# A change to a kernel

A Trainium2 kernel in raw Bass. Each change is traced through the code before it is run; then its result is given, and at the end why.

## The reference

~~~python
import numpy as np
import jax
import jax.numpy as jnp
def _softmax(x, axis=-1):
    return jax.nn.softmax(x, axis=axis)
def _gelu(x):
    return jax.nn.gelu(x, approximate=True)
def _silu(x):
    return jax.nn.silu(x)
def _sigmoid(x):
    return jax.nn.sigmoid(x)
def _layernorm(x, axis=-1, eps=1e-05):
    m = jnp.mean(x, axis=axis, keepdims=True)
    v = jnp.var(x, axis=axis, keepdims=True)
    return (x - m) / jnp.sqrt(v + eps)
def _scatter_add(tgt, idx, src, axis=0):
    return tgt.at[idx].add(src)
def _segment_sum(src, seg, n):
    return jax.ops.segment_sum(src, seg, n)
kernel_name = 'mk_rec_standalone_d1_rec_r8_078547'
def setup_inputs(seed: int=0):
    np.random.seed(seed)
    _w = jnp.asarray
    def _rec_inputs():
        import jax
        import jax.numpy as jnp
        _rk = jax.random.key(seed)
        r_inputs = -4.11716e-05 + 1 * jax.random.normal(jax.random.fold_in(_rk, 1), (2048, 64, 256), jnp.float32)
        return r_inputs
    r_inputs = _rec_inputs()
    def _L0_rec_setup():
        import jax, jax.numpy as jnp
        import numpy as np
        B, N, D = (1024, 64, 256)
        key = jax.random.key(seed)
        inputs = jax.random.normal(key, (B, N, D), dtype=jnp.float32)
        return {'inputs': inputs}
    _L0_rec_all = _L0_rec_setup()
    _L0_rec_in = {k: v for k, v in _L0_rec_all.items() if k in ()}
    del _L0_rec_all
    return {'r_inputs': r_inputs}
def reference(r_inputs):
    import jax
    import jax.numpy as jnp
    def _L0_rec_ref(inputs):
        import jax, jax.numpy as jnp
        import numpy as np
        B, N, D = (1024, 64, 256)
        Z = jnp.einsum('bnd,bmd->bnm', inputs, inputs)
        n = inputs.shape[1]
        li, lj = jnp.tril_indices(n, k=-1)
        return Z[:, li, lj]
    y = _L0_rec_ref(r_inputs)
    return y
_drawn_inputs = setup_inputs
def setup_inputs(seed=0):
    import zlib
    import numpy as np
    out = dict(_drawn_inputs(seed))
    spreads = {}
    factors = {}
    for name, (base, spread) in spreads.items():
        noise = np.random.default_rng([zlib.crc32(name.encode()), seed]).standard_normal(out[name].shape)
        drawn = base * np.exp(spread * noise) if base else spread * noise
        out[name] = jnp.asarray(drawn.astype(out[name].dtype))
    for name, factor in factors.items():
        out[name] = (out[name] * factor).astype(out[name].dtype)
    return out
~~~

## The kernel

This version passes the check below.

~~~python
from contextlib import ExitStack
import concourse.bass as bass
from concourse import mybir
F32 = mybir.dt.float32
PARTS = 128
HALF = PARTS // 2
BLOCK = 32
QUADRANTS = PARTS // BLOCK
SIDES = 2
def first_column(i):
    return i * (i - 1) // 2
def gram_lower_triangle(nc: bass.Bass, x: bass.AP, y: bass.AP):
    BATCHES, ROWS, DIM = x.shape
    PACKED = y.shape[1]
    JOINED = ROWS // BLOCK
    CHUNKS = DIM // BLOCK
    SLOTS = 2
    TILE = QUADRANTS * SIDES * SLOTS
    TILES = BATCHES // TILE
    PER_SIDE = QUADRANTS * SLOTS
    IN_RING = 8
    RING = 3
    BANKS = 4
    ARRAY_TILES = QUADRANTS * SIDES
    BEFORE_LOOP = TILES % RING
    LATE_CHUNK = CHUNKS - 2
    GROUP_TILES = 8
    GROUP = GROUP_TILES * TILE
    GROUPS = TILES // GROUP_TILES
    KEPT = GROUP // SIDES
    RUNS = KEPT // BLOCK
    PIECES = 4
    PIECE = ROWS // PIECES
    PIECE_LAG = GROUP_TILES + 2
    STORE_LAG = PIECE_LAG + 2 * PIECES + 2 + IN_RING
    x_pairs = x.rearrange("b (i r) d -> (b i) (r d)", r=JOINED)
    with ExitStack() as stack:
        def sbuf(name, shape):
            return stack.enter_context(nc.sbuf_tensor(name, shape, F32))
        def semaphore(name):
            return stack.enter_context(nc.semaphore(name))
        x_in = sbuf("x_in", [PARTS, IN_RING, SIDES * SLOTS, JOINED * DIM])
        x_turned = sbuf("x_turned", [PARTS, RING, SIDES * SLOTS, CHUNKS, ROWS])
        products = sbuf("products", [PARTS, 2, ROWS, KEPT])
        row_halves = sbuf("row_halves", [PARTS, ROWS, RUNS, BLOCK])
        packed_rows = sbuf("packed_rows", [PARTS, 2, RUNS, PACKED])
        banks = [stack.enter_context(nc.psum_tensor(f"slot_banks{s}", [PARTS, BANKS, 8, ROWS], F32))
                 for s in range(SLOTS)]
        loaded = [semaphore(f"loaded{k}") for k in range(IN_RING)]
        turned = [semaphore(f"turned{j}") for j in range(RING)]
        multiplied = [semaphore(f"slot_multiplied{s}") for s in range(SLOTS)]
        kept = [[semaphore(f"kept{j}_{s}") for s in range(SLOTS)] for j in range(RING)]
        rows_turned = semaphore("rows_turned")
        packed_home = semaphore("packed_home")
        packed_across = semaphore("packed_across")
        stored = [semaphore(f"stored{b}") for b in range(2)]
        block = stack.enter_context(nc.Block())
        turned_ahead = [RING if j >= BEFORE_LOOP else 0 for j in range(RING)]
        kept_ahead = [(turned_ahead[j], RING if j + 1 >= BEFORE_LOOP else 0) for j in range(RING)]
        def turned_value(t):
            return turned_ahead[t % RING] + (t // RING + 1) * RING
        def kept_value(t, slot):
            return kept_ahead[t % RING][slot] + (t // RING + 1) * RING
        @block.sync
        def _(sync):
            def load(t):
                k = t % IN_RING
                if t >= IN_RING:
                    sync.wait_ge(turned[(t - IN_RING) % RING], turned_value(t - IN_RING))
                sync.dma_start(x_in[:, k], x_pairs[t * TILE * BLOCK:(t + 1) * TILE * BLOCK].rearrange(
                    "(k p) e -> p k e", p=PARTS)).then_inc(loaded[k], 16)
            def store(group):
                buffer = group % 2
                sync.wait_ge(packed_home, (group + 1) * PIECES)
                sync.wait_ge(packed_across, (group + 1) * (PIECES // 2))
                for run in range(RUNS):
                    first = group * GROUP + run * BLOCK * SIDES
                    rows = y[first:first + BLOCK * SIDES].rearrange("(t s u) c -> s t u c", s=SIDES, u=PER_SIDE)
                    for side in range(SIDES):
                        sync.dma_start(rows[side], packed_rows[side * HALF:side * HALF + BLOCK, buffer, run]).then_inc(
                            stored[buffer], 16)
            for t in range(TILES):
                load(t)
                group, behind = divmod(t - STORE_LAG, GROUP_TILES)
                if group >= 0 and behind == 0:
                    store(group)
            for group in range((TILES - 1 - STORE_LAG) // GROUP_TILES + 1, GROUPS):
                store(group)
            for b in range(2):
                sync.wait_ge(stored[b], (GROUPS - b + 1) // 2 * SIDES * RUNS * 16)
        @block.gpsimd
        def _(pool):
            for j in range(RING):
                if turned_ahead[j]:
                    pool.sem_inc(turned[j], turned_ahead[j])
                for slot in range(SLOTS):
                    if kept_ahead[j][slot]:
                        pool.sem_inc(kept[j][slot], kept_ahead[j][slot])
            for group in range(GROUPS):
                buffer = group % 2
                if group >= 2:
                    pool.wait_ge(stored[buffer], group // 2 * SIDES * RUNS * 16)
                for piece in range(PIECES // 2, PIECES):
                    pool.wait_ge(rows_turned, group * PIECES + piece + 1)
                    for i in range(max(BLOCK + 1, piece * PIECE), (piece + 1) * PIECE):
                        for side in range(SIDES):
                            first = side * HALF
                            last = nc.gpsimd.tensor_copy(
                                packed_rows[first:first + BLOCK, buffer, :,
                                            first_column(i) + BLOCK:first_column(i) + i],
                                row_halves[first + BLOCK:first + HALF, i, :, 0:i - BLOCK])
                    last.then_inc(packed_across, 1)
        @block.vector
        def _(dve):
            def turn(t):
                k, j = t % IN_RING, t % RING
                dve.wait_ge(loaded[k], (t // IN_RING + 1) * 16)
                if t >= RING:
                    dve.wait_ge(multiplied[SLOTS - 1], (t - RING + 1) * ARRAY_TILES)
                nc.vector.transpose(
                    x_turned[:, j].rearrange("p k c (i r) -> p k r c i", r=JOINED),
                    x_in[:, k].rearrange("p k (r c d) -> p k r c d", r=JOINED, c=CHUNKS)).then_inc(turned[j], RING)
            def turn_rows(group, piece):
                rows = slice(piece * PIECE, (piece + 1) * PIECE)
                if piece == 0:
                    last = (group + 1) * GROUP_TILES - 1
                    dve.wait_ge(kept[last % RING][SLOTS - 1], kept_value(last, SLOTS - 1))
                if group > 0:
                    dve.wait_ge(packed_home, (group - 1) * PIECES + piece + 1)
                    if piece >= PIECES // 2:
                        dve.wait_ge(packed_across, (group - 1) * (PIECES // 2) + piece - PIECES // 2 + 1)
                nc.vector.transpose(
                    row_halves[:, rows].rearrange("p i h j -> p (i h) j"),
                    products[:, group % 2, rows, :].rearrange("p i (h q) -> p (i h) q", q=BLOCK)).then_inc(
                    rows_turned, 1)
            for t in range(TILES):
                turn(t)
                group, behind = divmod(t - PIECE_LAG, GROUP_TILES)
                if group >= 0 and behind % 2 == 0:
                    turn_rows(group, behind // 2)
            for n in range((TILES - 1 - PIECE_LAG) // 2 + 1, GROUPS * PIECES):
                turn_rows(n // PIECES, n % PIECES)
        @block.tensor
        def _(pe):
            def multiply(j, step, first_of_all=False):
                pe.wait_ge(turned[j], step)
                for slot in range(SLOTS):
                    if slot > 0 and not first_of_all:
                        pe.wait_ge(kept[(j - 1) % RING][slot], step)
                    for c in range(CHUNKS):
                        if slot == SLOTS - 1 and c == LATE_CHUNK:
                            pe.wait_ge(kept[j][0], step)
                        for g in range(QUADRANTS):
                            for side in range(SIDES):
                                rows = x_turned[g * BLOCK:(g + 1) * BLOCK, j, side * SLOTS + slot, c, :]
                                done = nc.tensor.matmul(
                                    banks[slot][side * HALF:(side + 1) * HALF, g, 0, :], rows, rows,
                                    start=c == 0, stop=c == CHUNKS - 1)
                                if c == CHUNKS - 1:
                                    done.then_inc(multiplied[slot], 1)
            for t in range(BEFORE_LOOP):
                multiply(t, RING, first_of_all=t == 0)
            laps = TILES // RING
            with pe.Fori(2 * RING, (laps + 2) * RING, RING) as step:
                for n in range(RING):
                    multiply((BEFORE_LOOP + n) % RING, step)
        @block.scalar
        def _(act):
            def keep(t, slot):
                group, in_group = divmod(t, GROUP_TILES)
                if group >= 2 and in_group == 0 and slot == 0:
                    act.wait_ge(rows_turned, (group - 1) * PIECES)
                act.wait_ge(multiplied[slot], (t + 1) * ARRAY_TILES)
                first = in_group * PER_SIDE + slot * QUADRANTS
                nc.scalar.copy(products[:, group % 2, :, first:first + QUADRANTS],
                               banks[slot][:, :, 0, :].rearrange("p g i -> p i g")).then_inc(kept[t % RING][slot], RING)
            def pack(n, quarter):
                group, piece = divmod(n, PIECES)
                buffer = group % 2
                if piece == 0 and quarter == 0 and group >= 2:
                    act.wait_ge(stored[buffer], group // 2 * SIDES * RUNS * 16)
                if quarter == 0:
                    act.wait_ge(rows_turned, n + 1)
                first = piece * PIECE + quarter * (PIECE // 4)
                for i in range(max(1, first), first + PIECE // 4):
                    at = first_column(i)
                    if i < BLOCK:
                        last = nc.scalar.copy(packed_rows[:, buffer, :, at:at + i], row_halves[:, i, :, 0:i])
                    elif i % 2 == 0:
                        two = packed_rows[:, buffer, :, at:at + 2 * i].rearrange("p h (w c) -> p h w c", w=2)
                        last = nc.scalar.copy(two[:, :, :, 0:BLOCK],
                                              row_halves[:, i:i + 2].rearrange("p w h j -> p h w j"))
                if quarter == 3:
                    last.then_inc(packed_home, 1)
            behind = 0
            for t in range(TILES):
                for slot in range(SLOTS):
                    keep(t, slot)
                    if 2 * t + slot > 2 * PIECE_LAG:
                        pack(behind // 4, behind % 4)
                        behind += 1
            for n in range(behind, GROUPS * PIECES * 4):
                pack(n // 4, n % 4)
def kernel(r_inputs):
    import numpy as np
    from concourse import bacc
    from concourse.bass_utils import run_bass_kernel_spmd
    x = np.ascontiguousarray(r_inputs)
    batches, rows, _ = x.shape
    nc = bacc.Bacc("TRN2", target_bir_lowering=False, num_devices=1)
    x_dram = nc.dram_tensor("x_dram", x.shape, F32, kind="ExternalInput").ap()
    y_dram = nc.dram_tensor("y_dram", (batches, rows * (rows - 1) // 2), F32, kind="ExternalOutput").ap()
    gram_lower_triangle(nc, x_dram, y_dram)
    result = run_bass_kernel_spmd(nc, [{"x_dram": x}], core_ids=[0])
    return result.results[0]["y_dram"]
~~~

## The check

Each version is built for the chip and then run in the instruction-level simulator with its race detector on. The run must end, and the outputs must be finite and agree with the reference within bounds. A version can fail by a data race, a semaphore race, a deadlock, NaN or inf, wrong values, a read of memory that it has not written, or a refusal by the build. The simulator fills memory that was never written with NaN and refuses most reads of bytes that still belong to an earlier tile.

## Change 1, to the kernel above

~~~diff
--- before.py
+++ after.py
@@ -15,24 +15,32 @@
     JOINED = ROWS // BLOCK
     CHUNKS = DIM // BLOCK
     SLOTS = 2
-    TILE = QUADRANTS * SIDES * SLOTS
+    PER_SIDE = QUADRANTS * SLOTS
+    TILE = SIDES * PER_SIDE
     TILES = BATCHES // TILE
-    PER_SIDE = QUADRANTS * SLOTS
     IN_RING = 8
-    RING = 3
+    APART = range(2, 5)
+    ARRAY_TILES = QUADRANTS * SIDES
+    LAP = 3
+    LAPS = -(-TILES // LAP)
+    BLANK = LAPS * LAP - TILES
+    SETS = 2
+    SET_SLOTS = LAP * SLOTS // SETS
     BANKS = 4
-    ARRAY_TILES = QUADRANTS * SIDES
-    BEFORE_LOOP = TILES % RING
-    LATE_CHUNK = CHUNKS - 2
     GROUP_TILES = 8
+    GROUP_SLOTS = GROUP_TILES * SLOTS
     GROUP = GROUP_TILES * TILE
     GROUPS = TILES // GROUP_TILES
     KEPT = GROUP // SIDES
     RUNS = KEPT // BLOCK
+    KEPT_RING = 3
     PIECES = 4
+    LONG_PIECES = PIECES // 2
     PIECE = ROWS // PIECES
-    PIECE_LAG = GROUP_TILES + 2
-    STORE_LAG = PIECE_LAG + 2 * PIECES + 2 + IN_RING
+    PIECE_LAG = GROUP_TILES + 3
+    PACK_LAG = 2 * PIECE_LAG + 1
+    STORE_LAG = PIECE_LAG + 2 * PIECES + 3 + IN_RING
+    STORES = SIDES * 16
     x_pairs = x.rearrange("b (i r) d -> (b i) (r d)", r=JOINED)
     with ExitStack() as stack:
         def sbuf(name, shape):
@@ -40,167 +48,209 @@
         def semaphore(name):
             return stack.enter_context(nc.semaphore(name))
         x_in = sbuf("x_in", [PARTS, IN_RING, SIDES * SLOTS, JOINED * DIM])
-        x_turned = sbuf("x_turned", [PARTS, RING, SIDES * SLOTS, CHUNKS, ROWS])
-        products = sbuf("products", [PARTS, 2, ROWS, KEPT])
+        x_turned = sbuf("x_turned", [PARTS, LAP, SIDES * SLOTS, CHUNKS, ROWS])
+        products = sbuf("products", [PARTS, KEPT_RING, ROWS, KEPT])
         row_halves = sbuf("row_halves", [PARTS, ROWS, RUNS, BLOCK])
         packed_rows = sbuf("packed_rows", [PARTS, 2, RUNS, PACKED])
-        banks = [stack.enter_context(nc.psum_tensor(f"slot_banks{s}", [PARTS, BANKS, 8, ROWS], F32))
-                 for s in range(SLOTS)]
+        bank_sets = [stack.enter_context(nc.psum_tensor(f"bank_set{s}", [PARTS, BANKS, 8, ROWS], F32))
+                     for s in range(SETS)]
         loaded = [semaphore(f"loaded{k}") for k in range(IN_RING)]
-        turned = [semaphore(f"turned{j}") for j in range(RING)]
-        multiplied = [semaphore(f"slot_multiplied{s}") for s in range(SLOTS)]
-        kept = [[semaphore(f"kept{j}_{s}") for s in range(SLOTS)] for j in range(RING)]
+        turned = [semaphore(f"turned{j}") for j in range(LAP)]
+        kept = [semaphore(f"set_kept{s}") for s in range(SETS)]
+        tile_multiplied = [semaphore(f"tile_multiplied{j}") for j in range(LAP)]
+        half_multiplied = semaphore("half_multiplied")
         rows_turned = semaphore("rows_turned")
         packed_home = semaphore("packed_home")
         packed_across = semaphore("packed_across")
+        last_carried = semaphore("last_carried")
+        last_packed = semaphore("last_packed")
         stored = [semaphore(f"stored{b}") for b in range(2)]
         block = stack.enter_context(nc.Block())
-        turned_ahead = [RING if j >= BEFORE_LOOP else 0 for j in range(RING)]
-        kept_ahead = [(turned_ahead[j], RING if j + 1 >= BEFORE_LOOP else 0) for j in range(RING)]
-        def turned_value(t):
-            return turned_ahead[t % RING] + (t // RING + 1) * RING
-        def kept_value(t, slot):
-            return kept_ahead[t % RING][slot] + (t // RING + 1) * RING
+        def place(t):
+            return divmod(t + BLANK, LAP)
+        def piece_rows(piece):
+            return slice(ROWS - (piece + 1) * PIECE, ROWS - piece * PIECE)
+        def wait_packed_free(engine, group):
+            if group >= 2:
+                engine.wait_ge(stored[group % 2], group // 2 * STORES)
+        def pack_short(copy, group, i):
+            at = first_column(i)
+            return copy(packed_rows[:, group % 2, :, at:at + i], row_halves[:, i, :, 0:i])
+        def pack_long_pair(copy, group, i):
+            at = first_column(i)
+            two = packed_rows[:, group % 2, :, at:at + 2 * i].rearrange("p h (w c) -> p h w c", w=2)
+            return copy(two[:, :, :, 0:BLOCK], row_halves[:, i:i + 2].rearrange("p w h j -> p h w j"))
+        def carry_across(copy, group, i, side):
+            first, at = side * HALF, first_column(i)
+            return copy(packed_rows[first:first + BLOCK, group % 2, :, at + BLOCK:at + i],
+                        row_halves[first + BLOCK:first + HALF, i, :, 0:i - BLOCK])
         @block.sync
         def _(sync):
             def load(t):
                 k = t % IN_RING
                 if t >= IN_RING:
-                    sync.wait_ge(turned[(t - IN_RING) % RING], turned_value(t - IN_RING))
-                sync.dma_start(x_in[:, k], x_pairs[t * TILE * BLOCK:(t + 1) * TILE * BLOCK].rearrange(
-                    "(k p) e -> p k e", p=PARTS)).then_inc(loaded[k], 16)
-            def store(group):
-                buffer = group % 2
+                    lap, j = place(t - IN_RING)
+                    sync.wait_ge(turned[j], (lap + 1) * LAP)
+                elif t in APART:
+                    sync.wait_ge(loaded[t - 1], SIDES * 16)
+                group, in_group = divmod(t, GROUP_TILES)
+                for side in range(SIDES):
+                    first = (group * GROUP + side * KEPT + in_group * PER_SIDE) * BLOCK
+                    sync.dma_start(x_in[:, k, side * SLOTS:(side + 1) * SLOTS],
+                                   x_pairs[first:first + PER_SIDE * BLOCK].rearrange("(k p) e -> p k e", p=PARTS)
+                                   ).then_inc(loaded[k], 16)
+            def store(group, columns):
+                for side in range(SIDES):
+                    first = group * GROUP + side * KEPT
+                    sync.dma_start(y[first:first + KEPT, columns].rearrange("(h q) c -> q h c", q=BLOCK),
+                                   packed_rows[side * HALF:side * HALF + BLOCK, group % 2, :, columns]).then_inc(
+                        stored[group % 2], 16)
+            def store_whole(group):
                 sync.wait_ge(packed_home, (group + 1) * PIECES)
-                sync.wait_ge(packed_across, (group + 1) * (PIECES // 2))
-                for run in range(RUNS):
-                    first = group * GROUP + run * BLOCK * SIDES
-                    rows = y[first:first + BLOCK * SIDES].rearrange("(t s u) c -> s t u c", s=SIDES, u=PER_SIDE)
-                    for side in range(SIDES):
-                        sync.dma_start(rows[side], packed_rows[side * HALF:side * HALF + BLOCK, buffer, run]).then_inc(
-                            stored[buffer], 16)
+                sync.wait_ge(packed_across, (group + 1) * LONG_PIECES)
+                store(group, slice(0, PACKED))
             for t in range(TILES):
                 load(t)
                 group, behind = divmod(t - STORE_LAG, GROUP_TILES)
                 if group >= 0 and behind == 0:
-                    store(group)
-            for group in range((TILES - 1 - STORE_LAG) // GROUP_TILES + 1, GROUPS):
-                store(group)
+                    store_whole(group)
+            for group in range((TILES - 1 - STORE_LAG) // GROUP_TILES + 1, GROUPS - 1):
+                store_whole(group)
+            group, long_rows = GROUPS - 1, first_column(BLOCK)
+            sync.wait_ge(packed_home, group * PIECES + LONG_PIECES)
+            sync.wait_ge(packed_across, (group + 1) * LONG_PIECES)
+            sync.wait_ge(last_carried, 1)
+            store(group, slice(long_rows, PACKED))
+            sync.wait_ge(packed_home, GROUPS * PIECES - 1)
+            sync.wait_ge(last_packed, 1)
+            store(group, slice(0, long_rows))
             for b in range(2):
-                sync.wait_ge(stored[b], (GROUPS - b + 1) // 2 * SIDES * RUNS * 16)
+                groups = (GROUPS - b + 1) // 2
+                sync.wait_ge(stored[b], (groups + (1 if group % 2 == b else 0)) * STORES)
         @block.gpsimd
         def _(pool):
-            for j in range(RING):
-                if turned_ahead[j]:
-                    pool.sem_inc(turned[j], turned_ahead[j])
-                for slot in range(SLOTS):
-                    if kept_ahead[j][slot]:
-                        pool.sem_inc(kept[j][slot], kept_ahead[j][slot])
+            pool.sem_inc(kept[1], LAP)
             for group in range(GROUPS):
-                buffer = group % 2
-                if group >= 2:
-                    pool.wait_ge(stored[buffer], group // 2 * SIDES * RUNS * 16)
-                for piece in range(PIECES // 2, PIECES):
+                last_group = group == GROUPS - 1
+                wait_packed_free(pool, group)
+                for piece in range(LONG_PIECES):
                     pool.wait_ge(rows_turned, group * PIECES + piece + 1)
-                    for i in range(max(BLOCK + 1, piece * PIECE), (piece + 1) * PIECE):
-                        for side in range(SIDES):
-                            first = side * HALF
-                            last = nc.gpsimd.tensor_copy(
-                                packed_rows[first:first + BLOCK, buffer, :,
-                                            first_column(i) + BLOCK:first_column(i) + i],
-                                row_halves[first + BLOCK:first + HALF, i, :, 0:i - BLOCK])
+                    rows = piece_rows(piece)
+                    for i in range(max(BLOCK + 1, rows.start), rows.stop):
+                        for side in range(1 if last_group else SIDES):
+                            last = carry_across(nc.gpsimd.tensor_copy, group, i, side)
                     last.then_inc(packed_across, 1)
+            pool.wait_ge(packed_across, GROUPS * LONG_PIECES)
+            pool.wait_ge(rows_turned, GROUPS * PIECES)
+            rows = piece_rows(PIECES - 1)
+            for i in range(1, rows.stop):
+                last = pack_short(nc.gpsimd.tensor_copy, GROUPS - 1, i)
+            last.then_inc(last_packed, 1)
         @block.vector
         def _(dve):
             def turn(t):
-                k, j = t % IN_RING, t % RING
-                dve.wait_ge(loaded[k], (t // IN_RING + 1) * 16)
-                if t >= RING:
-                    dve.wait_ge(multiplied[SLOTS - 1], (t - RING + 1) * ARRAY_TILES)
+                k, (lap, j) = t % IN_RING, place(t)
+                dve.wait_ge(loaded[k], (t // IN_RING + 1) * (SIDES * 16))
+                if lap > 0:
+                    dve.wait_ge(tile_multiplied[j], lap * ARRAY_TILES)
                 nc.vector.transpose(
                     x_turned[:, j].rearrange("p k c (i r) -> p k r c i", r=JOINED),
-                    x_in[:, k].rearrange("p k (r c d) -> p k r c d", r=JOINED, c=CHUNKS)).then_inc(turned[j], RING)
-            def turn_rows(group, piece):
-                rows = slice(piece * PIECE, (piece + 1) * PIECE)
+                    x_in[:, k].rearrange("p k (r c d) -> p k r c d", r=JOINED, c=CHUNKS)).then_inc(turned[j], LAP)
+            def turn_rows(n):
+                group, piece = divmod(n, PIECES)
+                rows = piece_rows(piece)
                 if piece == 0:
-                    last = (group + 1) * GROUP_TILES - 1
-                    dve.wait_ge(kept[last % RING][SLOTS - 1], kept_value(last, SLOTS - 1))
+                    lap, s = divmod(((group + 1) * GROUP_SLOTS - 1 + BLANK * SLOTS) // SET_SLOTS, SETS)
+                    dve.wait_ge(kept[s], (lap + 1 + s) * LAP)
                 if group > 0:
-                    dve.wait_ge(packed_home, (group - 1) * PIECES + piece + 1)
-                    if piece >= PIECES // 2:
-                        dve.wait_ge(packed_across, (group - 1) * (PIECES // 2) + piece - PIECES // 2 + 1)
+                    dve.wait_ge(packed_home, n - PIECES + 1)
+                    if piece < LONG_PIECES:
+                        dve.wait_ge(packed_across, (group - 1) * LONG_PIECES + piece + 1)
                 nc.vector.transpose(
                     row_halves[:, rows].rearrange("p i h j -> p (i h) j"),
-                    products[:, group % 2, rows, :].rearrange("p i (h q) -> p (i h) q", q=BLOCK)).then_inc(
+                    products[:, group % KEPT_RING, rows, :].rearrange("p i (h q) -> p (i h) q", q=BLOCK)).then_inc(
                     rows_turned, 1)
+            for j in range(BLANK):
+                nc.vector.memset(x_turned[:, j], 0.0).then_inc(turned[j], LAP)
+            turned_rows = 0
             for t in range(TILES):
                 turn(t)
-                group, behind = divmod(t - PIECE_LAG, GROUP_TILES)
-                if group >= 0 and behind % 2 == 0:
-                    turn_rows(group, behind // 2)
-            for n in range((TILES - 1 - PIECE_LAG) // 2 + 1, GROUPS * PIECES):
-                turn_rows(n // PIECES, n % PIECES)
+                if t >= PIECE_LAG and (t - PIECE_LAG) % 2 == 0:
+                    turn_rows(turned_rows)
+                    turned_rows += 1
+            for n in range(turned_rows, GROUPS * PIECES):
+                turn_rows(n)
+            wait_packed_free(dve, GROUPS - 1)
+            dve.wait_ge(rows_turned, (GROUPS - 1) * PIECES + LONG_PIECES)
+            for i in range(BLOCK + 1, ROWS):
+                last = carry_across(nc.vector.tensor_copy, GROUPS - 1, i, 1)
+            last.then_inc(last_carried, 1)
         @block.tensor
         def _(pe):
-            def multiply(j, step, first_of_all=False):
+            def multiply(j, step):
                 pe.wait_ge(turned[j], step)
                 for slot in range(SLOTS):
-                    if slot > 0 and not first_of_all:
-                        pe.wait_ge(kept[(j - 1) % RING][slot], step)
+                    s, at = divmod(j * SLOTS + slot, SET_SLOTS)
+                    if s == 1 and at == 0:
+                        pe.wait_ge(kept[1], step)
                     for c in range(CHUNKS):
-                        if slot == SLOTS - 1 and c == LATE_CHUNK:
-                            pe.wait_ge(kept[j][0], step)
+                        if j == LAP - 1 and slot == SLOTS - 1 and c == CHUNKS - 2:
+                            pe.wait_ge(kept[0], step)
                         for g in range(QUADRANTS):
                             for side in range(SIDES):
                                 rows = x_turned[g * BLOCK:(g + 1) * BLOCK, j, side * SLOTS + slot, c, :]
                                 done = nc.tensor.matmul(
-                                    banks[slot][side * HALF:(side + 1) * HALF, g, 0, :], rows, rows,
+                                    bank_sets[s][side * HALF:(side + 1) * HALF, g, at, :], rows, rows,
                                     start=c == 0, stop=c == CHUNKS - 1)
                                 if c == CHUNKS - 1:
-                                    done.then_inc(multiplied[slot], 1)
-            for t in range(BEFORE_LOOP):
-                multiply(t, RING, first_of_all=t == 0)
-            laps = TILES // RING
-            with pe.Fori(2 * RING, (laps + 2) * RING, RING) as step:
-                for n in range(RING):
-                    multiply((BEFORE_LOOP + n) % RING, step)
+                                    if slot == SLOTS - 1:
+                                        done.then_inc(tile_multiplied[j], 1)
+                                    elif at == SET_SLOTS - 1:
+                                        done.then_inc(half_multiplied, 1)
+            with pe.Fori(LAP, (LAPS + 1) * LAP, LAP) as step:
+                for j in range(LAP):
+                    multiply(j, step)
         @block.scalar
         def _(act):
-            def keep(t, slot):
-                group, in_group = divmod(t, GROUP_TILES)
-                if group >= 2 and in_group == 0 and slot == 0:
-                    act.wait_ge(rows_turned, (group - 1) * PIECES)
-                act.wait_ge(multiplied[slot], (t + 1) * ARRAY_TILES)
-                first = in_group * PER_SIDE + slot * QUADRANTS
-                nc.scalar.copy(products[:, group % 2, :, first:first + QUADRANTS],
-                               banks[slot][:, :, 0, :].rearrange("p g i -> p i g")).then_inc(kept[t % RING][slot], RING)
-            def pack(n, quarter):
-                group, piece = divmod(n, PIECES)
-                buffer = group % 2
-                if piece == 0 and quarter == 0 and group >= 2:
-                    act.wait_ge(stored[buffer], group // 2 * SIDES * RUNS * 16)
+            def keep(lap, s):
+                act.wait_ge(half_multiplied if s == 0 else tile_multiplied[LAP - 1], (lap + 1) * ARRAY_TILES)
+                begin = (lap * SETS + s) * SET_SLOTS - BLANK * SLOTS
+                slot, end = max(0, begin), begin + SET_SLOTS
+                while slot < end:
+                    group, in_group = divmod(slot, GROUP_SLOTS)
+                    count = min(end - slot, GROUP_SLOTS - in_group)
+                    if group >= KEPT_RING and in_group == 0:
+                        act.wait_ge(rows_turned, (group - KEPT_RING + 1) * PIECES)
+                    last = nc.scalar.copy(
+                        products[:, group % KEPT_RING, :, in_group * QUADRANTS:(in_group + count) * QUADRANTS].rearrange(
+                            "p i (m g) -> p i m g", g=QUADRANTS),
+                        bank_sets[s][:, :, slot - begin:slot - begin + count, :].rearrange("p g m i -> p i m g"))
+                    slot += count
+                last.then_inc(kept[s], LAP)
+            def pack(n):
+                group, quarter = divmod(n, PIECES * 4)
+                piece, quarter = divmod(quarter, 4)
+                if piece == 0 and quarter == 0:
+                    wait_packed_free(act, group)
                 if quarter == 0:
-                    act.wait_ge(rows_turned, n + 1)
-                first = piece * PIECE + quarter * (PIECE // 4)
+                    act.wait_ge(rows_turned, group * PIECES + piece + 1)
+                first = piece_rows(piece).start + quarter * (PIECE // 4)
                 for i in range(max(1, first), first + PIECE // 4):
-                    at = first_column(i)
                     if i < BLOCK:
-                        last = nc.scalar.copy(packed_rows[:, buffer, :, at:at + i], row_halves[:, i, :, 0:i])
+                        last = pack_short(nc.scalar.copy, group, i)
                     elif i % 2 == 0:
-                        two = packed_rows[:, buffer, :, at:at + 2 * i].rearrange("p h (w c) -> p h w c", w=2)
-                        last = nc.scalar.copy(two[:, :, :, 0:BLOCK],
-                                              row_halves[:, i:i + 2].rearrange("p w h j -> p h w j"))
+                        last = pack_long_pair(nc.scalar.copy, group, i)
                 if quarter == 3:
                     last.then_inc(packed_home, 1)
-            behind = 0
-            for t in range(TILES):
-                for slot in range(SLOTS):
-                    keep(t, slot)
-                    if 2 * t + slot > 2 * PIECE_LAG:
-                        pack(behind // 4, behind % 4)
-                        behind += 1
-            for n in range(behind, GROUPS * PIECES * 4):
-                pack(n // 4, n % 4)
+            n = 0
+            for lap in range(LAPS):
+                for s in range(SETS):
+                    keep(lap, s)
+                    while n + PACK_LAG < (lap * SETS + s + 1) * SET_SLOTS - BLANK * SLOTS:
+                        pack(n)
+                        n += 1
+            for n in range(n, (GROUPS * PIECES - 1) * 4):
+                pack(n)
 def kernel(r_inputs):
     import numpy as np
     from concourse import bacc
~~~

### Trace

1. Hunks, in order.
- Constants: TILE 16, TILES 128, LAP 3, LAPS 43, BLANK 1, SETS 2, SET_SLOTS 3, KEPT_RING 3, LONG_PIECES 2, PIECE_LAG 11, PACK_LAG 23, STORE_LAG 30, STORES 32, GROUPS 16, KEPT 64, RUNS 2.
- Buffers: `products` gets three slots; `bank_sets[s]`; new semaphores `kept[s]`, `tile_multiplied[j]`, `half_multiplied`, `last_carried`, `last_packed`; `piece_rows` reversed.
- Sync: two loads per tile, new batch order, two stores per group, last group split.
- Pool: `kept[1]` pre-raised by 3; last group side 0 only, plus short rows.
- Vector: memset of blank tile, new waits, final side-1 carry.
- Tensor: one loop, three PSUM positions per set.
- Scalar: `keep(lap, s)`, `pack(n)`, new interleave.

2. SBUF bytes per partition: `x_in` 8·4·512·4 = 65536; `x_turned` 3·4·8·64·4 = 24576; `products` 3·64·64·4 = 49152; `row_halves` 16384; `packed_rows` 2·2·2016·4 = 32256. Total 187904, about 183.5 KiB, under the roughly 208 KiB usable. PSUM is unchanged, 8 banks.

3. Loads. Each tile gives 2·16 = 32 on `loaded[k]`; `turn` waits `(t // IN_RING + 1) * 32`. Can the next use fill this count early? Load t ≥ 8 waits `turned[j] >= (lap+1)*3` for `place(t-8)`. `turned[0]`: memset 3, tile 2 (lap 1) 6; `turned[1]`: tile 0 (lap 0) 3. The value matches that tile's transpose, which closes it. `APART` waits 32 on `loaded[1..3]`, their full first count.

4. Layout. A side's load covers 8 batches·32 rows as "(k p)": batch = base + slot·4 + g. `keep` writes column `in_group*4 + g`, with slot-in-group = tile·2 + slot, so column = in_group_tile·8 + slot·4 + g, the batch offset from `group*GROUP + side*KEPT`. The store reads "(h q)" with q the partition, h the run: column h·32+q. The mapping agrees.

5. PSUM accumulation. j·2+slot = 0..5 maps to set 0 positions 0,1,2 and set 1 positions 0,1,2, at byte 256·at of bank g. `start=c == 0` at position 1 clears bits for the bank × quadrant; the Trainium skill, PSUM — Partial Sum Buffer, states that bits are cleared and data kept. Position 0's group finished its eight chunks before, so its data survive for `keep`. The two sides use partitions 0–63 and 64–127, different quadrants; each row tile g has its own bank.

6. Does TensorE write a set while ScalarE reads it? Set 1: `pe.wait_ge(kept[1], step)` before position 0; step = 3(lap+1); `kept[1]` = 3 + 3 per `keep(·,1)`, so lap L needs L keeps, that is `keep(L-1,1)`. Set 0: in lap L at j=2, slot 1, c=6, `kept[0] >= 3(L+1)` needs `keep(L,0)`, ahead of lap L+1's writes. `keep(L,0)` waits `half_multiplied >= 8(L+1)`, raised only at j=1, slot 0 (at == 2), eight per lap. At j=0 and j=2 slot 0 has at = 0 and 1, no increment. `keep(L,1)` waits `tile_multiplied[2]`, the last matmuls of set 1. Each increment rides on its own matmul. Closed both ways.

7. `x_turned` reuse: `turn` waits `tile_multiplied[j] >= lap*8`, the slot-1 matmuls of the previous lap; matmuls complete in program order per the Trainium skill, TensorE: Matmul & The Clock Gate, so slot 0's reads are done too. Tile 2 overwriting the memset waits 8 on `tile_multiplied[0]`, which follows the memset through `turned[0]`. Last tile 127: place (42, 2), the loop's final lap, step 129.

8. `keep` ranges. (0,0): begin −2, slot 0, end 1, PSUM position 2, which is tile 0 slot 0. (0,1): begin 1, slots 1–3. Last (42,1): begin 253, end 256. A split case: (2,1) begin 13, end 16; (5,1) begin 31: slot 31 of group 1, then 32, 33 of group 2, two copies, the increment on the second, same strict-FIFO queue, disjoint bytes. Ring reuse: group ≥ 3 waits `rows_turned >= (group-2)*4`, all four pieces of group−3.

9. `turn_rows` piece 0: group 0: (15+2)//3 = 5 → lap 2, s 1, value (2+1+1)·3 = 12 = 3 + three keeps, `keep(2,1)`. Group 1: 33//3 = 11 → (5,1), holding slot 31. Group 2: 49//3 = 16 → (8,0), begin 46, slots 46–48, value 27 = nine keeps. Group 15: 257//3 = 85 → (42,1), value 132 = 3+129. All exact.

10. Cycle? VectorE turns piece n after `turn(11+2n)`. It needs the keep of slot up to 16g+17, tile 8g+8, already turned. It needs `packed_home >= n-3`, pack index 4n−13, issued after the keep whose end exceeds slot 4n+10, at most end 4n+13, tile 2n+6: turned. ScalarE's `pack(4m)` follows a keep with end ≥ 4m+24 and waits for piece m, which follows `turn(11+2m)`; that turn needs, besides its loads, multiplies three tiles back, whose `kept` waits are older keeps. ScalarE's next keep is needed by TensorE only for later tiles. `keep` for group g waits pieces of g−3, long issued. Store of group g follows load 30+8g, which needs `turn(8g+22)`; the last piece 4g+3 follows `turn(8g+17)`. `wait_packed_free` for g+2 blocks at slot about 16g+56; VectorE meanwhile needs loads only to tile 8g+30 and piece 4g+8's predecessor packs, all earlier. No cycle appears.

11. `row_halves` reuse: pieces 0, 1 are now rows 48–63 and 32–47, the long ones; Pool handles `range(LONG_PIECES)` and VectorE waits `packed_across` for `piece < LONG_PIECES`. Consistent. `packed_home` n−3 is the same piece of the previous group.

12. `pack_long_pair` writes columns at..at+32 and at+i..at+i+32, and at+i = first_column(i+1). `carry_across` writes at+32..at+i on partitions first..first+31, disjoint. Row 32 needs no carry.

13. Tail. In-loop stores: t = 30+8g ≤ 127, groups 0–12; then range(97//8+1 = 13, 15). Group 15 long part, columns 496..2016: `packed_home >= 62` (pieces 0, 1), `packed_across >= 32`, `last_carried`. VectorE's carry waits `stored[1] >= 224` (groups 1..13, seven·32) and `rows_turned >= 62`, its own semaphore. It moves 32 partitions from 96 to 64, one input, matching quadrant-start operands; Pool's carry writes partitions 0–31 only.

14. Short part, columns 0..496, overlapping the long store in time but not in columns. ScalarE packs n < 252, through piece 2, `packed_home` final 63, waited as 63. Pool packs rows 1–15 after `rows_turned >= 64` and its own `packed_across >= 32`; columns 0..120, disjoint from ScalarE's 120..496. Pool's earlier `wait_packed_free` covers the buffer. Pool reads all 128 partitions of `row_halves`, all written by the transpose.

15. `stored` counts: can a later store fill 224? Group 15's stores follow packs that follow that wait. For group g, the wait `g//2*32` is the full total until g's own store. Final: b=0, 8·32 = 256; b=1, 9·32 = 288, seven whole groups plus four DMAs. Both match.

16. Weighing. No fault was found. The riskiest new access is TensorE writing set 0 in the next lap, closed by `pe.wait_ge(kept[0], step)`; next is the split final store, closed by `last_carried` and `last_packed`. Residual risk lies in the VectorE cross-quadrant copy and the four-dimensional PSUM read being accepted by the build. The version is expected to pass.

Verdict before the run: it passes the check (chance of passing: 80 in 100).

### Result

The version passed the check. It also gave the right result on a Trainium2 chip.

## Why change 1 passed

A near version failed with a data race:

~~~text
RaceCondition: Serialization hazard (Pool instruction with Q7 core 0 reading SBUF partitions 32-47 then Pool instruction with Q7 core 2 reading SBUF partitions 32-47): the earlier instruction is Pool instruction #965 and engine Pool is only synchronized with Pool instructions through #934 when the current instruction issues; two Q7 cores both reading, or both writing, the same 16 SBUF partitions at the same time can corrupt data and hang the Pool engine (seen on trn2 hardware). Make the Pool engine wait for the earlier instruction's completion before it issues the current one.
Earlier instruction:
[cut]
~~~

From that version to this one:

~~~diff
--- before.py
+++ after.py
@@ -141,4 +141,5 @@
                             last = carry_across(nc.gpsimd.tensor_copy, group, i, side)
                     last.then_inc(packed_across, 1)
+            pool.wait_ge(packed_across, GROUPS * LONG_PIECES)
             pool.wait_ge(rows_turned, GROUPS * PIECES)
             rows = piece_rows(PIECES - 1)
~~~

The weak place is the Pool tail, where Pool changes from `carry_across` to `pack_short`. The last group's side-0 carries write partitions 0–31 from `row_halves` partitions 32–63, and the message has core 0 reading 32–47 there. `pack_short` spans all 128 partitions, so core 2 reads its own 32–47.

`pool.wait_ge(packed_across, GROUPS * LONG_PIECES)` waits for 32, raised by Pool's last carry, so the carries finish first. Without it only `rows_turned >= 64` remains. VectorE's highest wait on `packed_across` is 14·2+2 = 30, so that orders Pool only through group 14. The gap from #934 to #965 is 31, the count of rows 33–63. The pair is therefore likely the last carry and the first `pack_short`.

The deciding rule comes from the message: two Q7 cores must not both read, or both write, the same 16 partitions unsynchronised. The Trainium skill, GPSIMD Engine Reference, states that consecutive Pool instructions are no barrier between cores. The original kernel ran only carries on Pool, each side always from the same partitions, and needed no such wait. The near version on a chip: not run.

The trace in hindsight. The forecast was right. The decisive line appears in step 14, "its own `packed_across >= 32`", but the step never examined which Q7 cores read partitions 32–47. Step 16 named PSUM set 0 and the split store as riskiest and left out the Pool tail.

One slip: step 8 lists "(2,1) begin 13, end 16" under "A split case"; slots 13–15 lie in group 0 and take one copy. The other counts recompute, among them 187904 bytes, 132, 224 and 288.

The pass settles both doubts of step 16: the VectorE copy from partitions 96–127 to 64–95 and the four-dimensional PSUM read were built and ran right on the chip.

To carry over. When a change puts a GpSimd instruction with a new source-to-destination partition mapping after cross-partition GpSimd copies, list which core reads each 16 partitions in both.
